# A change to a kernel

A Trainium2 kernel in raw Bass. Each change is traced through the code before it is run; then its result is given, and at the end why.

## The inputs

The reference program's inputs, by name, type and shape:

~~~text
x: float32 [1250, 768]
src: int32 [40000]
dst: int32 [40000]
L0_gnn_W1: float32 [768, 1024]
L0_gnn_a_src1: float32 [4, 256]
L0_gnn_a_dst1: float32 [4, 256]
L0_gnn_b1: float32 [1024]
L0_gnn_g1: float32 [1024]
L0_gnn_be1: float32 [1024]
L0_gnn_Wr1: float32 [768, 1024]
L0_gnn_br1: float32 [1024]
L0_gnn_W2: float32 [1024, 768]
L0_gnn_a_src2: float32 [1, 768]
L0_gnn_a_dst2: float32 [1, 768]
L0_gnn_b2: float32 [768]
L0_gnn_g2: float32 [768]
L0_gnn_be2: float32 [768]
L0_gnn_Wr2: float32 [1024, 768]
L0_gnn_br2: float32 [768]
L0_ffn_W1: float32 [8, 768, 384]
L0_ffn_b1: float32 [8, 384]
L0_ffn_W2: float32 [8, 384, 768]
L0_ffn_b2: float32 [8, 768]
L0_ffn_Wr: float32 [768, 8]
L0_ffn_br: float32 [8]
~~~

## The kernel

This version passes the check below. Parts that the changes do not touch are left out, as marked.

~~~python
from contextlib import ExitStack
import numpy as np
import concourse.bass as bass
from concourse import mybir
F32 = mybir.dt.float32
BF16 = mybir.dt.bfloat16
I32 = mybir.dt.int32
U32 = mybir.dt.uint32
I16 = mybir.dt.int16
U16 = mybir.dt.uint16
ALU = mybir.AluOpType
ACT = mybir.ActivationFunctionType
AX = mybir.AxisListType.X
ds = bass.ds
N, D = 1250, 768
TP, NT = 125, 10
H, HC = 4, 256
C1 = H * HC
# ... lines 19 to 24 left out
KD, K1 = D // 128, C1 // 128
X2 = 2 * D
# ... lines 27 to 32 stand in the diff
MAGIC = 12582912.0
CHUNKS = [(0, 4), (4, 4), (8, 2)]
# ... lines 35 to 38 left out
HT = NT // 2
# ... lines 40 to 47 left out
class Chain:
    def __init__(self, eng, sem):
        self.eng, self.sem, self.base, self.n = eng, sem, 0, 0
    def link(self, ins):
        self.n += 1
        ins.then_inc(self.sem, 1)
        self.eng.wait_ge(self.sem, self.base + self.n)
# ... lines 55 to 57 left out
        self.base, self.n = self.kept + trip * per, 0
    def leave(self, passes):
        assert self.n == self.per, (self.n, self.per)
        self.base, self.n = self.kept + passes * self.per, 0
def gnn_ffn(nc, x, src, dst, W1, a_src1, a_dst1, b1, g1, be1, Wr1, br1, W2, a_src2, a_dst2, b2, g2, be2, Wr2,
            br2, F1, fb1, F2, fb2, Fr, fbr, out):
# ... lines 64 to 72 stand in the diff
        def sem(name):
            return ctx.enter_context(nc.semaphore(name))
        RX = region("RX", NT * D)
        RW1 = region("RW1", KD * 2 * C1)
        RC = region("RC", NT * N // 2)
# ... lines 78 to 85 stand in the diff
                v = reg[0:rows, at[0]:at[0] + words]
                at[0] += words
                assert at[0] <= reg.shape[1], (at[0], reg.shape)
                return v
            return take
        def r3(v, a):
            return v.rearrange("p (a b) -> p a b", a=a)
# ... lines 93 to 102 left out
        mv = k(2, TP)
        veps = k(1, TP)
        rstd = k(1, TP)
# ... lines 106 to 118 left out
        ix8 = k(8, TP).bitcast(U32)
# ... lines 120 to 122 left out
        acum = k(8, TP)
        posn = k(8, TP)
# ... lines 125 to 130 stand in the diff
        w1s = r3(RW1[:, 0:KD * C1], KD)
        wr1s = r3(RW1[:, KD * C1:2 * KD * C1], KD)
        xl = RXL[0:TP, :].rearrange("p (t h c) -> p t h c", t=NT, h=H)
        cnt = RC[0:TP, :].bitcast(U16).rearrange("p (m d) -> p m d", m=NT)
# ... lines 135 to 141 stand in the diff
        ohq = a(2 * (GC * TP + 1) // 2, TP).bitcast(BF16).rearrange("p (s w) -> p s w", s=2)[:, :, 0:GC * TP]
        qT = a(NCH + 16, TP)
# ... lines 144 to 164 left out
        as_bc = r3(RW1[0:TP, 0:H * N], H)
        lmt = RW1[0:TP, H * N:H * N + N // 2].bitcast(BF16).rearrange("p (m d) -> p m d", m=NT)
        jmax = [RB[0:TP, 0:N], jmax1]
        rst = RB[0:TP, N:N + C1]
        admT = RW1[0:2 * H * NT, H * N + N // 2:H * N + N // 2 + TP]
# ... lines 170 to 176 stand in the diff
        s0 = NT * 2 * DW
        hn = [RW1[0:TP, NT * H * XW:NT * H * XW + C1], RXL[0:TP, s0:s0 + C1]]
        stg = [RXL[0:TP, s0 + C1 + i * D:s0 + C1 + (i + 1) * D] for i in range(2)]
# ... lines 180 to 185 left out
        a2bc = c(2 * D, TP).rearrange("p (m c w) -> p m c w", m=2, c=2)
        xin = c(D, TP)
# ... lines 188 to 213 stand in the diff
        n_f = d(8, 1)
        incl = d(8, 1)
        one8 = d(8, 1)
        jump = d(8, 1)
        iota32 = d(32, 1)
        slot_f = r3(d(3 * 32, 1), 3)
        slot_i = r3(d(3 * 32, 1).bitcast(I32), 3)
        iscr2 = d(32, 1).bitcast(I32)
        past = r3(d(32 * (E - 1), 1), 32)
        hops = r3(d(32 * (E - 1), 1), 32)
# ... lines 224 to 237 stand in the diff
        ld_x0 = sem("ld_x0")
        ld_x = sem("ld_x")
# ... lines 240 to 289 left out
        tile_done = sem("tile_done")
        hb_kept = sem("hb_kept")
        ld_w2 = sem("ld_w2")
# ... lines 293 to 311 left out
        xs_zeroed = sem("xs_zeroed")
# ... lines 313 to 323 left out
        row2_done = sem("row2_done")
        norm2_done = sem("norm2_done")
# ... lines 326 to 332 stand in the diff
        router_done = sem("router_done")
        top_ready = sem("top_ready")
        rank_done = sem("rank_done")
        pos_ready = sem("pos_ready")
# ... lines 337 to 343 stand in the diff
        xs_loaded = sem("xs_loaded")
        xs_turned = sem("xs_turned")
# ... lines 346 to 351 left out
        mm2_done = sem("mm2_done")
        y_ready = sem("y_ready")
# ... lines 354 to 362 stand in the diff
            if m == NT - 1:
                eng.wait_ge(tile_done, HT * (p + 1))
            else:
                eng.wait_ge(row_step, (NT - 1) * p + m + 1)
        def rows(eng, o, i, s):
            eng.dma_start(o[0:112], i[0:112]).then_inc(s, 16)
            eng.dma_start(o[112:TP], i[112:TP]).then_inc(s, 16)
        @block.sync
        def _(sp):
# ... lines 372 to 378 left out
            rows(sp, xall[:, 1:NT, :], x_t[1:NT].rearrange("t p d -> p t d"), ld_x)
            sp.dma_start(abc[:, 0, :], a_src1.rearrange("h c -> (h c)")[None, :].to_broadcast([128, C1])).then_inc(ld_a, 16)
            sp.dma_start(abc[:, 1, :], a_dst1.rearrange("h c -> (h c)")[None, :].to_broadcast([128, C1])).then_inc(ld_a, 16)
# ... lines 382 to 388 stand in the diff
                zero_rows(xs_d, t)
# ... lines 390 to 397 stand in the diff
            sp.wait_ge(adm_stored, 16)
            for h in range(1, H):
                for half in range(2):
                    sp.dma_start(rrow[h].rearrange("p (e q d) -> p e q d", e=2, q=2)[:, half],
                                 adm_d[:, h].rearrange("q t d -> q (t d)")[None, :, half * HN:(half + 1) * HN]
                                 .to_broadcast([TP, 2, HN])).then_inc(rrow_loaded[h], 16)
# ... lines 404 to 416 stand in the diff
            sp.dma_start(br1_bc, br1[None, :].to_broadcast([TP, C1])).then_inc(ld_br1, 16)
            rows(sp, rsb, res1_d[0], res_loaded)
            sp.wait_ge(tile_done, HT * PASSES)
            sp.dma_start(xin, br2[None, :].to_broadcast([TP, D])).then_inc(ld_off, 16)
            for m, w in enumerate((a_src2, a_dst2)):
                sp.dma_start(a2bc[:, m].rearrange("p c w -> p (c w)"), w.to_broadcast([TP, D])).then_inc(ld_a2, 16)
# ... lines 423 to 442 left out
            for m, w in enumerate((b2, g2)):
                sp.dma_start(bia2[:, m, :], w[None, :].to_broadcast([TP, D])).then_inc(ld_d, 16)
# ... lines 445 to 453 stand in the diff
                sp.wait_ge(xr_stored[i], 32 * HT)
                load_xr(i)
            sp.wait_ge(res2_done, NT)
            load_expert(0)
            load_expert(1)
            sp.wait_ge(prob2_ready, NT)
            sp.dma_start(fb2_bc.rearrange("p (e f) -> p e f", e=E), fb2[None].to_broadcast([128, E, D])).then_inc(ld_fb, 16)
            for t in range(NT):
                if t == NT - 1:
# ... lines 463 to 495 stand in the diff
            g = nc.gpsimd
# ... lines 497 to 499 left out
            g.affine_select(out=ident, in_=ident, compare_op=ALU.not_equal, fill=1.0, base=0, pattern=[[-1, 128]],
                            channel_multiplier=1).then_inc(ident_ready, 1)
            pool.wait_ge(ident_ready, 1)
            pool.wait_ge(var_ready, 1)
            g.tensor_tensor(rstd, veps, mhalf, ALU.pow).then_inc(rstd_ready, 1)
# ... lines 505 to 520 left out
            own.link(g.affine_select(out=upper, in_=upper, compare_op=ALU.is_gt, fill=0.0, base=0,
                                     pattern=[[1, TP]], channel_multiplier=-1))
            own.link(g.tensor_scalar(negib, ident[0:TP, 0:TP], NEG, None, ALU.mult))
            own.link(g.iota(iscr[:, 128:136], pattern=[[1, 8]], base=0, channel_multiplier=0))
# ... lines 525 to 530 stand in the diff
                g.tensor_tensor(rstd, veps, mhalf, ALU.pow).then_inc(rstd_ready, 1)
            pool.wait_ge(wa1_ready, 1)
            g.memset(xl[:, :, :, HC:XW], 1.0).then_inc(ones_ready, 1)
            with pool.Fori(0, NT) as t:
                pool.wait_ge(var_ready, t + NT + 1)
                g.tensor_tensor(rstd, veps, mhalf, ALU.pow).then_inc(rstd_ready, 1)
            pool.wait_ge(tile_done, HT * PASSES)
            g.memset(xl2[:, :, 0:1, D2:DW], 1.0).then_inc(ones2_ready, 1)
            for i in range(2):
                pool.wait_ge(xr_stored[i], 32 * HT)
# ... lines 541 to 547 stand in the diff
                pool.wait_ge(pos_ready, t + 1)
                for m in range(2):
                    g.indirect_dma_start(out=xs_d, out_offset=bass.IndirectOffsetOnAxis(ap=pos_all[:, t, m:m + 1], axis=0),
                                         in_=xfr[t % 2], in_offset=None).then_inc(rows_sent, 16)
            for t in range(NT):
                for m in range(2):
                    pool.wait_ge(var_ready, 2 * NT + 2 * t + m + 1)
                    g.tensor_tensor(rstd, veps, mhalf, ALU.pow).then_inc(rstd_ready, 1)
# ... lines 556 to 587 stand in the diff
            own = Chain(dve, dve_own)
            def norm_stats(t):
# ... lines 590 to 593 left out
                v.tensor_scalar(veps, mv[:, 1:2], EPS, None, ALU.add).then_inc(var_ready, 1)
            def norm_apply(t):
# ... lines 596 to 598 left out
                v.tensor_scalar(xn[t % 2], xall[:, t, :], mv[:, 0:1], rstd, ALU.subtract, ALU.mult).then_inc(xn_ready, 1)
# ... lines 600 to 611 left out
            v.tensor_tensor(gbc, ones[0:EG, None, 0:NW].to_broadcast([EG, 2 * CG, NW]),
                            gmm[:, :, None].to_broadcast([EG, 2 * CG, NW]), ALU.mult).then_inc(edges_ready, 1)
# ... lines 614 to 658 left out
            def wa1_part(k0, k1):
                for i in range(k0 * 2 * H, k1 * 2 * H):
# ... lines 661 to 663 left out
                    v.tensor_tensor_reduce(
                        out=jnk[:, i % 3, :], in0=w1s[:, kk, h * HC:(h + 1) * HC], in1=abc[:, m, h * HC:(h + 1) * HC],
                        scale=1.0, scalar=0.0, op0=ALU.mult, op1=ALU.add,
                        accum_out=wa1[:, kk, m * H + h:m * H + h + 1]).then_inc(wa1_step, 1)
# ... lines 668 to 687 left out
            for t in range(NT):
                for h in range(H):
# ... lines 690 to 696 left out
                    v.tensor_tensor_reduce(out=jmax[i % 2], in0=as_bc[:, h, :], in1=PSA[0:TP, LM[t % 2]:LM[t % 2] + N],
                                           scale=1.0, scalar=3 * NEG, op0=ALU.add, op1=ALU.max,
                                           accum_out=mx[:, h, t:t + 1]).then_inc(max_step, 1)
# ... lines 700 to 754 left out
            def as2(t):
                dve.wait_ge(proj_kept, 2 * t + 2)
                for m, col in enumerate((as2c, ad2c)):
                    last = v.tensor_tensor_reduce(
                        out=jas2[:, t % 2, m],
                        in0=xl2[:, t, :, 0:D2], in1=a2bc[:, m], scale=1.0, scalar=0.0, op0=ALU.mult, op1=ALU.add,
                        accum_out=col[:, t:t + 1])
# ... lines 762 to 790 left out
            for t in range(NT):
# ... lines 792 to 796 left out
                v.tensor_tensor_reduce(out=jmax2[:, t % 2, :], in0=as2_bc, in1=PSA[0:TP, LM2[t % 2]:LM2[t % 2] + N], scale=1.0,
                                       scalar=3 * NEG, op0=ALU.add, op1=ALU.max,
                                       accum_out=mx[:, 0, t:t + 1]).then_inc(max2_step, 1)
# ... lines 800 to 807 left out
            for m in range(NT):
                dve.wait_ge(exp2_ready, m + 1)
                v.tensor_tensor(p2[m], p2[m], e2b, ALU.max).then_inc(exp2_joined, 1)
                dve.wait_ge(exp2_joined, m + 1)
                v.scalar_tensor_tensor(p2[m], p2[m], 2.0, cnt[:, m, :], ALU.min, ALU.mult).then_inc(prob2_ready, 1)
                if m == 2:
                    res_out(NT - 1)
            def d_stats(row):
# ... lines 816 to 819 left out
                v.tensor_scalar(veps, mv[:, 1:2], EPS, None, ALU.add).then_inc(var_ready, 1)
            def d_norm(t):
# ... lines 822 to 826 left out
                for m, c in enumerate((c0, c1)):
                    last = v.scalar_tensor_tensor(hb2[b][:, m * D2:(m + 1) * D2], ps[c][0:TP, 0:D2], rden2[:, b:b + 1],
                                                  bia2[:, 0, m * D2:(m + 1) * D2], ALU.mult, ALU.add)
                last.then_inc(norm2_done, 1)
                dve.wait_ge(norm2_done, t + 1)
# ... lines 832 to 842 stand in the diff
                b = t % 2
                dve.wait_ge(rstd_ready, 2 * NT + 2 * t + 2)
# ... lines 845 to 871 stand in the diff
            dve.wait_ge(ld_wr, 32)
# ... lines 873 to 889 left out
            own.link(v.tensor_tensor(past, iota32[:, :, None].to_broadcast([1, 32, E - 1]),
                                     incl[:, None, 0:E - 1].to_broadcast([1, 32, E - 1]), ALU.is_ge))
            own.link(v.tensor_tensor(hops, past, jump[:, None, 0:E - 1].to_broadcast([1, 32, E - 1]), ALU.mult))
            v.tensor_reduce(slot_f[:, 0, :], past, AX, ALU.add)
            own.link(v.tensor_reduce(slot_f[:, 1, :], hops, AX, ALU.add))
            own.link(v.scalar_tensor_tensor(slot_f[:, 1, :], iota32, 128.0, slot_f[:, 1, :], ALU.mult, ALU.add))
            own.link(v.tensor_scalar(slot_f[:, 1, :], slot_f[:, 1, :], float(E * CAP - 128), None, ALU.min))
            own.link(v.tensor_copy(slot_f[:, 2, 0:8], incl))
            own.link(v.tensor_scalar(slot_f[:, 2, 8:9], incl[:, 7:8], -1.0, None, ALU.add))
            v.tensor_copy(slot_i, slot_f).then_inc(slots_ready, 1)
            dve.wait_ge(slots_ready, 1)
# ... lines 901 to 918 stand in the diff
            add_b1(0)
            with dve.Fori(1, total) as n:
# ... lines 921 to 941 stand in the diff
            def xt_keep(t):
                act.wait_ge(xt_turned, t + 1)
                s.copy(xTt[t][:, 0:4, :].rearrange("p a b -> p (a b)"), ps[6][:, 0:4 * TP]).then_inc(xt_ready, 1)
                s.copy(xTt[t][:, 4:6, :].rearrange("p a b -> p (a b)"), ps[7][:, 0:2 * TP]).then_inc(xt_ready, 1)
            def dense_keep(t, j):
                act.wait_ge(dense_done, 2 * t + j + 1)
                s.copy(xl[:, t, 2 * j:2 * j + 2, 0:HC], r3(ps[j][0:TP, :], 2)).then_inc(dense_act, 1)
            def hist_keep(w):
                act.wait_ge(hist_done, w + 1)
                s.copy(cnt[:, :, w * WD:(w + 1) * WD], r3(ps[2 + w % 2][0:TP, 0:NT * WD], NT)).then_inc(hist_kept, 1)
            def small_keep(t):
                act.wait_ge(small_done, t + 1)
                s.copy(as_ad[:, t, :], ps[5][0:TP, 400:408]).then_inc(small_kept, 1)
# ... lines 955 to 969 left out
            def mask(t):
# ... lines 971 to 974 left out
                s.activation(lmt, cnt[:, :, t * TP:(t + 1) * TP], ACT.Relu, bias=ones[0:TP, 0:1],
                             scale=-1.0).then_inc(lmt_ready, 1)
            def res_keep(n):
# ... lines 978 to 981 left out
                s.copy(rst[:, j * 512:(j + 1) * 512], ps[j][0:TP, :]).then_inc(res1_kept, 1)
# ... lines 983 to 986 left out
            for h in range(H):
                for c, (b0, nb) in enumerate(CHUNKS):
                    i = 3 * h + c
                    act.wait_ge(asb_done, i + 1)
                    s.copy(as_bc[:, h, b0 * TP:(b0 + nb) * TP], ps[2 + i % 3][0:TP, 0:nb * TP]).then_inc(asb_kept, 1)
# ... lines 992 to 999 left out
            def rrow_keep(c):
                act.wait_ge(rrow_done, c + 1)
                s.copy(rrow[0][:, c * 500:(c + 1) * 500], ps[5 + c % 3][0:TP, 0:500]).then_inc(rrow_kept, 1)
# ... lines 1003 to 1015 left out
            def hb_keep(p, i):
                n = HT * p + i
                act.wait_ge(tile_done, n + 1)
                s.copy(hb[:, (p % 2) * HT + i, p // 2, :], ps[n % 7][0:TP, 0:XW]).then_inc(hb_kept, 1)
            def h1_keep(t):
                for m in range(2):
                    act.wait_ge(h1_turned, 2 * t + m + 1)
                    s.copy(h1T[t % 3][:, 4 * m:4 * m + 4, :], r3(ps[5 + m][:, 0:4 * TP], 4)).then_inc(h1_kept, 1)
            def proj_keep(t):
                for m in range(2):
                    act.wait_ge(proj_done, 2 * t + m + 1)
                    s.copy(xl2[:, t, m, 0:D2], ps[m][0:TP, 0:D2]).then_inc(proj_kept, 1)
# ... lines 1028 to 1031 left out
            s.copy(admT, ps[7][0:2 * H * NT, 0:TP]).then_inc(admT_ready, 1)
# ... lines 1033 to 1053 left out
            def mask2(t):
                if t >= 2:
                    act.wait_ge(lm2_done, t - 1)
                s.activation(lmt2[:, t % 2], cnt[:, :, t * TP:(t + 1) * TP], ACT.Relu, bias=ones[0:TP, 0:1],
                             scale=-1.0).then_inc(lmt2_ready, 1)
# ... lines 1059 to 1061 left out
            for c, (b0, nb) in enumerate(CHUNKS):
                act.wait_ge(asb2_done, c + 1)
                s.copy(as2_bc[:, b0 * TP:(b0 + nb) * TP], ps[c][0:TP, 0:nb * TP]).then_inc(asb2_kept, 1)
            for t in range(2, NT):
                mask2(t)
            for c in range(5):
                act.wait_ge(rrow2_done, c + 1)
                s.copy(r2row[:, c * 500:(c + 1) * 500], ps[RR2[c]][0:TP, 0:500]).then_inc(rrow2_kept, 1)
            act.wait_ge(rrow2_kept, 5)
            for m in range(NT):
# ... lines 1072 to 1076 left out
                s.activation(e2b, r2row[:, N:2 * N], ACT.Exp, bias=as2_sl[:, m:m + 1]).then_inc(exp2_ready, 1)
            for t in range(NT):
# ... lines 1079 to 1090 stand in the diff
            def h_keep(n):
                act.wait_ge(h_turned, n + 1)
# ... lines 1093 to 1117 stand in the diff
            tr = nc.tensor.transpose
            idt = ident[0:TP, 0:TP]
# ... lines 1120 to 1143 left out
            def hist(w):
# ... lines 1145 to 1152 left out
                with pe.Fori(0, trips) as r:
                    pe.wait_ge(onehot_ready[b], pe.snap(off + r + 1))
# ... lines 1155 to 1164 left out
            for b in range(2):
                pe.sem_inc(onehot_free[b], 1)
# ... lines 1167 to 1354 left out
            def d_route(t):
                pe.wait_ge(xf_ready, t + 1)
# ... lines 1357 to 1390 left out
            for t in (NT - 2, NT - 1):
                if t == NT - 1:
                    d_route(t)
                d_logits(t)
# ... lines 1395 to 1402 stand in the diff
                pe.wait_ge(xs_loaded, 16 * (n + 1))
                if not (isinstance(n, int) and n == 0):
                    pe.wait_ge(xs_kept, 2 * n)
                for kk in range(KD):
# ... lines 1407 to 1414 stand in the diff
                    pe.wait_ge(h_added, n)
                for kk in range(KD):
                    last = mm(ps[2][:, 0:FI], xsT[:, kk, :], wbuf[:, ds(w0 + kk * FI, FI)], start=(kk == 0),
                              stop=(kk == KD - 1))
                last.then_inc(mm1_done, 1)
            def mm2(n):
                e = expert(n)
                w0 = pe.snap((e % WRING) * WE + KD * FI, min_val=0, max_val=WRING * WE)
                pe.wait_ge(h_kept, n + 1)
                if not (isinstance(n, int) and n == 0):
                    pe.wait_ge(y_ready, n)
                for kk in range(KF):
                    for c in range(2):
                        last = mm(ps[4 + c][:, 0:384], hT[:, kk, :], wbuf[:, ds(w0 + kk * D + c * 384, 384)],
                                  start=(kk == 0), stop=(kk == KF - 1))
                last.then_inc(mm2_done, 1)
            def h_turn(n):
                pe.wait_ge(h_ready, n + 1)
                if not (isinstance(n, int) and n == 0):
                    pe.wait_ge(h_kept, n)
                for kk in range(KF):
                    last = tr(ps[3][:, kk * 128:(kk + 1) * 128], gb[:, kk * 128:(kk + 1) * 128], ident)
# ... lines 1437 to 1442 stand in the diff
                mm1(n)
# ... lines 1444 to 1464 left out
~~~

## The check

Each version is built for the chip and then run in the instruction-level simulator with its race detector on. The run must end, and the outputs must be finite and agree with the reference within bounds. A version can fail by a data race, a semaphore race, a deadlock, NaN or inf, wrong values, a read of memory that it has not written, or a refusal by the build. The simulator fills memory that was never written with NaN and refuses most reads of bytes that still belong to an earlier tile.

## Change 1, to the kernel above

~~~diff
--- before.py
+++ after.py
@@ -27,6 +27,8 @@
 E, FI = 8, 384
 KF = FI // 128
 CAP = 1280
+XR = D + 1 + E
+NONE = 1 << 20
 NEG = -1.0e30
 EPS = 1e-5
 SLOPE = 0.2
@@ -64,9 +66,8 @@
     res1_d = nc.dram_tensor("res1_d", (NT, TP, C1), F32, kind="Internal").ap()
     xr_d = nc.dram_tensor("xr_d", (NT, TP, D), F32, kind="Internal").ap()
     adm_d = nc.dram_tensor("adm_d", (2, H, NT, TP), F32, kind="Internal").ap()
-    x1_d = nc.dram_tensor("x1_d", (NT, TP, D), F32, kind="Internal").ap()
-    xs_d = nc.dram_tensor("xs_d", (E * CAP, D), F32, kind="Internal").ap()
-    ys_d = nc.dram_tensor("ys_d", (E * CAP, D), F32, kind="Internal").ap()
+    xs_d = nc.dram_tensor("xs_d", (E * CAP, XR), F32, kind="Internal").ap()
+    out_t = out.rearrange("(t p) d -> t p d", p=TP)
     with ExitStack() as ctx:
         def region(name, words):
             return ctx.enter_context(nc.sbuf_tensor(name, [128, words], F32))
@@ -78,8 +79,8 @@
         RW2X = region("RW2X", K1 * X2 + NT * H * XW)
         RW2 = RW2X[:, 0:K1 * X2]
         RXL = RW2X[:, K1 * X2:K1 * X2 + NT * H * XW]
-        RB = region("RB", 3 * C1)
-        RK = region("RK", 1340)
+        RB = region("RB", 3 * C1 + 16)
+        RK = region("RK", 1324)
         def carver(reg):
             at = [0]
             def take(words, rows=128):
@@ -125,6 +126,11 @@
         jnk8 = k(8, TP)
         posf = k(2, TP)
         fbr_bc = k(8, TP)
+        nmx = k(2, TP)
+        gsum = k(2, TP)
+        gex = r3(k(2 * 8, TP), 2)
+        lgk = r3(k(2 * 8, TP), 2)
+        tok = k(NT, TP).bitcast(I32)
         wr_sb = r3(k(KD * E), KD)
         xall = r3(RX[0:TP, :], NT)
         xTt = [r3(RX[:, t * D:t * D + KD * TP], KD) for t in range(NT)]
@@ -135,7 +141,7 @@
         abc = r3(RXL[:, 8 * H * XW:8 * H * XW + 2 * C1], 2)
         xn = [RB[0:TP, i * D:(i + 1) * D] for i in range(2)]
         jnk = r3(RB[:, 2 * D:3 * D], 3)
-        zrow = RB[:, 3 * D:4 * D]
+        zrow = RB[:, 3 * D:3 * D + XR]
         a = carver(RW2)
         ohk_w = a(GC * NT * WD, TP)
         ohk = ohk_w.bitcast(BF16).rearrange("p (s c q) -> p s c q", s=2, c=GC)
@@ -170,7 +176,7 @@
         rrow = [RW2[0:TP, 0:2 * N]] + [RX[0:TP, i * 2 * N:(i + 1) * 2 * N] for i in range(3)]
         ering = RW2[0:TP, K1 * D:K1 * D + EBUF * N].rearrange("p (s q d) -> p s q d", s=EBUF, q=2)
         hb = RW1[0:TP, 0:NT * H * XW].rearrange("p (t h c) -> p t h c", t=NT, h=H)
-        bia = r3(RB[0:TP, :], 3)
+        bia = r3(RB[0:TP, 0:3 * C1], 3)
         w2s = r3(RW2[:, 0:K1 * D], K1)
         wr2s = r3(RW2[:, K1 * D:2 * K1 * D], K1)
         off2 = RW1[0:TP, 2 * KD * C1 - D:2 * KD * C1]
@@ -188,26 +194,20 @@
         lmt2 = RW1[0:TP, 4 * N:5 * N].bitcast(BF16).rearrange("p (s m d) -> p s m d", s=2, m=NT)
         jas2 = RW1[0:TP, 0:4 * D].rearrange("p (s m c w) -> p s m c w", s=2, m=2, c=2)
         jmax2 = r3(RW1[0:TP, 2 * N:4 * N], 2)
-        r2row = RX[0:TP, 0:2 * N]
-        p2 = [RW1[0:TP, m * N:(m + 1) * N] for m in range(NT - 1)] + [RX[0:TP, 2 * N:3 * N]]
-        as2_bc = RX[0:TP, 3 * N + 2 * D:4 * N + 2 * D]
+        c = carver(RX)
+        r2row = c(2 * N, TP)
+        p2 = [RW1[0:TP, m * N:(m + 1) * N] for m in range(NT - 1)] + [c(N, TP)]
+        xr = [c(D, TP), RB[0:TP, 2 * D:3 * D]]
+        xfr = [c(XR, TP), RB[0:TP, 3 * D:3 * D + XR]]
+        as2_bc = c(N, TP)
         e2b = as2_bc
-        hb2 = [RX[0:TP, 4 * N + 2 * D:4 * N + 3 * D]]
-        xr = [RX[0:TP, 3 * N:3 * N + D], RB[0:TP, 2 * D:3 * D]]
-        xfr = [RX[0:TP, 3 * N + D:3 * N + 2 * D], RB[0:TP, 3 * D:4 * D]]
+        hb2 = [c(D, TP)]
         bia2 = r3(RB[0:TP, 0:2 * D], 2)
-        x1 = r3(RX[0:TP, :], NT)
         WE = KD * FI + KF * D
         WRING = 4
         wbuf = RW2X[:, 0:WRING * WE]
         d = carver(RXL[:, s0:NT * H * XW])
-        lg_all = r3(d(NT * 8, TP), NT)
-        mx_all = r3(d(NT * 8, TP), NT)
-        gex = r3(d(NT * 8, TP), NT)
-        gw_all = r3(d(NT * 2, TP), NT)
         pos_all = r3(d(NT * 2, TP).bitcast(U32), NT)
-        gsum = d(NT, TP)
-        lg8 = d(8, TP)
         mx8 = d(8, TP)
         pausep = d(1, 1)
         cnt_f = d(8, 1)
@@ -224,14 +224,18 @@
         xfT = r3(d(KD * TP), KD)
         hb2.append(d(D, TP))
         f = carver(RW1)
-        xs = f(D)
+        xs = f(XR)
         xsT = r3(f(KD * 128), KD)
         gb = f(FI)
         hT = r3(f(KF * 128), KF)
         yb = f(D)
+        fb2g = f(D)
+        TR = 4
+        tgr = f(TR * (1 + E))
+        tgr_i = tgr.bitcast(I32)
+        gate_now = f(1)
+        tok_now = f(1).bitcast(I32)
         fb1_bc = f(E * FI)
-        YG = 8
-        yg = RW2[0:TP, 0:YG * 2 * D].rearrange("p (s m d) -> p s m d", s=YG, m=2)
         fb2_bc = RC[:, 0:E * D]
         PSA = ctx.enter_context(nc.psum_tensor("PSA", [128, 8 * 512], F32))
         ps = [PSA[:, i * 512:(i + 1) * 512] for i in range(8)]
@@ -326,7 +330,6 @@
         xr_loaded = [sem(f"xr_loaded{i}") for i in range(2)]
         x1_ready = sem("x1_ready")
         x1_stored = [sem(f"x1_stored{i}") for i in range(2)]
-        x1_loaded = sem("x1_loaded")
         xf_ready = sem("xf_ready")
         xf_turned = sem("xf_turned")
         xf_kept = sem("xf_kept")
@@ -337,7 +340,6 @@
         rows_sent = sem("rows_sent")
         count_done = sem("count_done")
         slots_ready = sem("slots_ready")
-        w_first = [sem(f"w_first{i}") for i in range(WRING)]
         w_in = [sem(f"w_in{i}") for i in range(E)]
         w_ready = sem("w_ready")
         ld_fb = sem("ld_fb")
@@ -354,9 +356,10 @@
         y_stored = sem("y_stored")
         gate_arg = sem("gate_arg")
         gate_exp = sem("gate_exp")
-        y_gathered = [sem(f"y_gathered{t}") for t in range(NT)]
-        combined = sem("combined")
-        out_stored = sem("out_stored")
+        tg_kept = sem("tg_kept")
+        gate_set = sem("gate_set")
+        tok_kept = sem("tok_kept")
+        bias_ready = sem("bias_ready")
         block = ctx.enter_context(nc.Block())
         def step_wait(eng, i):
             p, m = divmod(i, NT)
@@ -382,7 +385,7 @@
             sp.dma_start(wr1s, Wr1.rearrange("(k p) c -> p k c", p=128)).then_inc(ld_wr1, 16)
             def zero_rows(rows_d, i):
                 sp.dma_start(rows_d.rearrange("(p a) d -> p a d", p=128)[:, 8 * i:8 * i + 8, :],
-                             zrow[:, None, :].to_broadcast([128, 8, D])).then_inc(xs_zeroed, 16)
+                             zrow[:, None, :].to_broadcast([128, 8, XR])).then_inc(xs_zeroed, 16)
             sp.wait_ge(consts, 1)
             for t in range(NT):
                 sp.wait_ge(dense_act, 2 * t + 2)
@@ -390,8 +393,6 @@
             for t in range(NT):
                 sp.wait_ge(res1_kept, 2 * t + 2)
                 rows(sp, res1_d[t], rst, res1_stored)
-                if t % 2:
-                    zero_rows(ys_d, t // 2)
             sp.wait_ge(res1_stored, 32 * NT)
             sp.wait_ge(admT_ready, 1)
             sp.dma_start(adm_d.rearrange("q h t d -> (q h t) d"), admT).then_inc(adm_stored, 16)
@@ -404,13 +405,9 @@
             sp.dma_start(wr_sb, Fr.rearrange("(k p) e -> p k e", p=128)).then_inc(ld_wr, 16)
             sp.dma_start(fbr_bc, fbr[None, :].to_broadcast([TP, E])).then_inc(ld_wr, 16)
             sp.dma_start(off2, be2[None, :].to_broadcast([TP, D])).then_inc(ld_off, 16)
-            for i in range(HT):
-                sp.wait_ge(tile_done, HT * i + 1)
-                zero_rows(ys_d, HT + i)
-                if i == 2:
-                    sp.wait_ge(tile_done, HT * 2)
-                    sp.dma_start(w2s, W2.rearrange("(k p) c -> p k c", p=128)).then_inc(ld_w2, 16)
-            sp.wait_ge(xs_zeroed, 2 * NT * 16)
+            sp.wait_ge(tile_done, HT * 2)
+            sp.dma_start(w2s, W2.rearrange("(k p) c -> p k c", p=128)).then_inc(ld_w2, 16)
+            sp.wait_ge(xs_zeroed, NT * 16)
             for m, w in enumerate((b1, g1, be1)):
                 sp.dma_start(bia[:, m, :], w[None, :].to_broadcast([TP, C1])).then_inc(ld_bias, 16)
             sp.wait_ge(tile_done, HT * 6)
@@ -445,9 +442,9 @@
             def load_expert(e):
                 w0 = (e % WRING) * WE
                 sp.dma_start(wbuf[:, w0:w0 + KD * FI].rearrange("p (k f) -> p k f", k=KD),
-                             F1[e].rearrange("(k p) f -> p k f", p=128)).then_inc(w_first[e], 16)
+                             F1[e].rearrange("(k p) f -> p k f", p=128)).then_inc(w_in[e], 16)
                 sp.dma_start(wbuf[:, w0 + KD * FI:w0 + WE].rearrange("p (k f) -> p k f", k=KF),
-                             F2[e].rearrange("(k p) f -> p k f", p=128)).then_inc(w_first[e], 16)
+                             F2[e].rearrange("(k p) f -> p k f", p=128)).then_inc(w_in[e], 16)
             def load_xr(t):
                 rows(sp, xr[t % 2], xr_d[t], xr_loaded[t % 2])
             for i in range(2):
@@ -463,33 +460,29 @@
                     sp.wait_ge(row2_done, NT)
                     sp.dma_start(fb1_bc.rearrange("p (e f) -> p e f", e=E),
                                  fb1[None].to_broadcast([128, E, FI])).then_inc(ld_fb, 16)
-                    load_expert(2)
-                    load_expert(3)
                 sp.wait_ge(x1_ready, t + 1)
-                rows(sp, x1_d[t], xr[t % 2], x1_stored[t % 2])
+                rows(sp, out_t[t], xr[t % 2], x1_stored[t % 2])
                 if t + 2 < NT:
                     sp.wait_ge(x1_stored[t % 2], 32 * (t // 2 + 1))
                     sp.wait_ge(xf_ready, t + 1)
                     load_xr(t + 2)
-            sp.wait_ge(x1_ready, NT)
+            for e in range(2):
+                sp.wait_ge(w_in[e], 32)
+                sp.sem_inc(w_ready, 1)
+            sp.wait_ge(rows_sent, 32 * NT)
+            sp.dma_start(xs, xs_d[0:128, :]).then_inc(xs_loaded, 16)
+            load_expert(2)
+            load_expert(3)
             sp.wait_ge(slots_ready, 1)
-            sp.wait_ge(rows_sent, 32 * NT)
-            total = sp.value_load(slot_i[0:1, 2, 7:8], min_val=1, max_val=27)
-            def slot_row(n):
-                return sp.value_load(slot_i[0:1, 1, ds(n, 1)], min_val=0, max_val=E * CAP - 128)
-            sp.dma_start(xs, xs_d[ds(slot_row(0), 128), :]).then_inc(xs_loaded, 16)
-            sp.wait_ge(xs_turned, 1)
-            sp.dma_start(xs, xs_d[ds(slot_row(1), 128), :]).then_inc(xs_loaded, 16)
+            for e in range(2, E):
+                if e >= WRING:
+                    used = sp.value_load(slot_i[0:1, 2, e - WRING:e - WRING + 1], min_val=0, max_val=27)
+                    sp.wait_ge(mm2_done, used)
+                    load_expert(e)
+                sp.wait_ge(w_in[e], 32)
+                sp.sem_inc(w_ready, 1)
             for i in range(2):
                 sp.wait_ge(x1_stored[i], 32 * HT)
-            rows(sp, x1, x1_d.rearrange("t p d -> p t d"), x1_loaded)
-            with sp.Fori(1, total) as n:
-                sp.wait_ge(xs_turned, n + 1)
-                sp.dma_start(xs, xs_d[ds(slot_row(n + 1), 128), :]).then_inc(xs_loaded, 16)
-            with sp.Fori(0, NT) as t:
-                sp.wait_ge(combined, t + 1)
-                rows(sp, out.rearrange("(t p) d -> t p d", p=TP)[t], x1[:, t, :], out_stored)
-            sp.wait_ge(out_stored, 32 * NT)
         @block.gpsimd
         def _(pool):
             own = Chain(pool, pool_own)
@@ -525,6 +518,8 @@
             own.link(g.tensor_copy(iota8, iscr[:, 128:136]))
             own.link(g.tensor_scalar(base8, iota8, float(CAP), None, ALU.mult))
             own.link(g.memset(zrow, 0.0))
+            own.link(g.iota(zrow[:, D:D + 1].bitcast(I32), pattern=[[1, 1]], base=NONE, channel_multiplier=0))
+            own.link(g.iota(tok, pattern=[[TP, NT]], base=0, channel_multiplier=1))
             g.memset(acum, 0.0).then_inc(consts, 1)
             with pool.Fori(1, NT) as t:
                 pool.wait_ge(var_ready, t + 1)
@@ -541,7 +536,7 @@
             own.link(g.iota(iscr2, pattern=[[1, 32]], base=0, channel_multiplier=0))
             own.link(g.tensor_copy(iota32, iscr2))
             own.link(g.memset(one8, 1.0))
-            pool.wait_ge(xs_zeroed, 2 * NT * 16)
+            pool.wait_ge(xs_zeroed, NT * 16)
             def scatter(t):
                 if t:
                     pool.wait_ge(rows_sent, 32 * t)
@@ -556,32 +551,29 @@
                 if t:
                     scatter(t - 1)
             scatter(NT - 1)
-            def load_expert(e):
-                w0 = (e % WRING) * WE
-                pool.dma_start(wbuf[:, w0:w0 + KD * FI].rearrange("p (k f) -> p k f", k=KD),
-                               F1[e].rearrange("(k p) f -> p k f", p=128)).then_inc(w_in[e], 16)
-                pool.dma_start(wbuf[:, w0 + KD * FI:w0 + WE].rearrange("p (k f) -> p k f", k=KF),
-                               F2[e].rearrange("(k p) f -> p k f", p=128)).then_inc(w_in[e], 16)
-            pool.wait_ge(rows_sent, 32 * NT)
             pool.wait_ge(slots_ready, 1)
-            for e in range(E):
-                if e >= WRING:
-                    used = pool.value_load(slot_i[0:1, 2, e - WRING:e - WRING + 1], min_val=0, max_val=27)
-                    pool.wait_ge(mm2_done, used)
-                    own.link(g.tensor_tensor(pausep, one8[:, 0:1], one8[:, 0:1], ALU.mult))
-                    load_expert(e)
-                pool.wait_ge((w_first if e < WRING else w_in)[e], 32)
-                pool.sem_inc(w_ready, 1)
+            for i in range(2):
+                pool.wait_ge(x1_stored[i], 32 * HT)
+            def keep_tok(n):
+                at = pool.snap((n % TR) * (1 + E), min_val=0, max_val=(TR - 1) * (1 + E))
+                pool.wait_ge(tg_kept, n + 1)
+                if not (isinstance(n, int) and n == 0):
+                    pool.wait_ge(y_stored, n * 16)
+                g.tensor_copy(tok_now, tgr_i[:, ds(at, 1)]).then_inc(tok_kept, 1)
+                pool.wait_ge(tok_kept, n + 1)
+            def add_rows(n):
+                pool.wait_ge(y_ready, n + 1)
+                g.indirect_dma_start(out=out, out_offset=bass.IndirectOffsetOnAxis(ap=tok_now, axis=0), in_=yb,
+                                     in_offset=None, bounds_check=N - 1, oob_is_err=False,
+                                     compute_op=ALU.add).then_inc(y_stored, 16)
             total = pool.value_load(slot_i[0:1, 2, 7:8], min_val=1, max_val=27)
+            keep_tok(0)
+            add_rows(0)
+            with pool.Fori(1, total) as n:
+                keep_tok(n)
+                add_rows(n)
             pool.wait_ge(y_stored, total * 16)
             own.link(g.tensor_tensor(pausep, one8[:, 0:1], one8[:, 0:1], ALU.mult))
-            for t in range(NT):
-                if t >= YG:
-                    pool.wait_ge(combined, t - YG + 1)
-                for m in range(2):
-                    g.indirect_dma_start(out=yg[:, t % YG, m, :], out_offset=None, in_=ys_d,
-                                         in_offset=bass.IndirectOffsetOnAxis(ap=pos_all[:, t, m:m + 1], axis=0)
-                                         ).then_inc(y_gathered[t], 16)
         @block.vector
         def _(dve):
             v = nc.vector
@@ -832,11 +824,10 @@
                 d_stats(hb2[b])
             def d_x1(t):
                 b = t % 2
+                own.link(v.scalar_tensor_tensor(hb2[b], hb2[b], mv[:, 0:1], bia2[:, 1, :], ALU.subtract, ALU.mult))
                 dve.wait_ge(rstd_ready, 2 * NT + 2 * t + 1)
-                own.link(v.tensor_scalar(hb2[b], hb2[b], mv[:, 0:1], rstd, ALU.subtract, ALU.mult))
-                own.link(v.tensor_tensor(hb2[b], hb2[b], bia2[:, 1, :], ALU.mult))
                 dve.wait_ge(xr_loaded[b], 32 * (t // 2 + 1))
-                v.tensor_tensor(xr[b], hb2[b], xr[b], ALU.add).then_inc(x1_ready, 1)
+                v.scalar_tensor_tensor(xr[b], hb2[b], rstd, xr[b], ALU.mult, ALU.add).then_inc(x1_ready, 1)
                 dve.wait_ge(x1_ready, t + 1)
                 d_stats(xr[b])
             def d_xf(t):
@@ -845,27 +836,32 @@
                 if t >= 2:
                     dve.wait_ge(rows_sent, 32 * (t - 1))
                     dve.wait_ge(xf_turned, t - 1)
-                v.tensor_scalar(xfr[b], xr[b], mv[:, 0:1], rstd, ALU.subtract, ALU.mult).then_inc(xf_ready, 1)
+                v.tensor_scalar(xfr[b][:, 0:D], xr[b], mv[:, 0:1], rstd, ALU.subtract, ALU.mult).then_inc(xf_ready, 1)
             def d_top(t):
+                b = t % 2
                 dve.wait_ge(router_done, t + 1)
-                own.link(v.tensor_tensor(lg8, ps[7][0:TP, 256:264], fbr_bc, ALU.add))
+                own.link(v.tensor_tensor(lgk[:, b, :], ps[7][0:TP, 256:264], fbr_bc, ALU.add))
                 v.memset(pause, 0.0)
-                own.link(v.max(mx8, lg8))
+                own.link(v.max(mx8, lgk[:, b, :]))
                 v.memset(pause, 0.0)
-                own.link(v.max_index(ix8, mx8, lg8))
-                v.tensor_copy(lg_all[:, t, :], lg8)
-                v.tensor_copy(mx_all[:, t, :], mx8)
+                own.link(v.max_index(ix8, mx8, lgk[:, b, :]))
                 own.link(v.tensor_copy(ixf, ix8))
                 v.tensor_scalar(oh[:, 0, :], iota8, ixf[:, 0:1], None, ALU.is_equal)
                 own.link(v.tensor_scalar(oh[:, 1, :], iota8, ixf[:, 1:2], None, ALU.is_equal))
                 v.tensor_tensor(ohs, oh[:, 0, :], oh[:, 1, :], ALU.add).then_inc(top_ready, 1)
+                v.tensor_scalar(nmx[:, b:b + 1], mx8[:, 0:1], -1.0, None, ALU.mult).then_inc(gate_arg, 1)
             def d_pos(t):
+                b = t % 2
                 dve.wait_ge(rank_done, t + 1)
                 own.link(v.tensor_tensor(posn, ps[7][0:TP, 272:280], base8, ALU.add))
                 own.link(v.tensor_tensor(acum, acum, ohs, ALU.add))
                 for m in range(2):
                     own.link(v.tensor_tensor(jnk8, oh[:, m, :], posn, ALU.mult))
                     own.link(v.tensor_reduce(posf[:, m:m + 1], jnk8, AX, ALU.add))
+                dve.wait_ge(gate_exp, t + 1)
+                own.link(v.reciprocal(gsum[:, b:b + 1], gsum[:, b:b + 1]))
+                v.tensor_scalar(xfr[b][:, D + 1:XR], gex[:, b, :], gsum[:, b:b + 1], None, ALU.mult)
+                v.tensor_copy(xfr[b][:, D:D + 1].bitcast(I32), tok[:, t:t + 1])
                 v.tensor_copy(pos_all[:, t, :], posf).then_inc(pos_ready, 1)
                 dve.wait_ge(pos_ready, t + 1)
             dve.wait_ge(ld_d, 32)
@@ -901,18 +897,21 @@
             def expert(n):
                 return dve.value_load(slot_i[0:1, 0, ds(n, 1)], min_val=0, max_val=E - 1)
             def add_b1(n):
-                e = expert(n)
+                if isinstance(n, int) and n == 0:
+                    e = 0
+                else:
+                    e = expert(n)
                 dve.wait_ge(mm1_done, n + 1)
                 if not (isinstance(n, int) and n == 0):
                     dve.wait_ge(h_turned, n)
                 v.tensor_tensor(gb, ps[2][:, 0:FI], fb1_bc[:, ds(e * FI, FI)], ALU.add).then_inc(h_added, 1)
             def add_b2(n):
-                e = expert(n)
                 dve.wait_ge(mm2_done, n + 1)
+                dve.wait_ge(bias_ready, n + 1)
                 dve.wait_ge(y_stored, n * 16)
                 for m in range(2):
-                    last = v.tensor_tensor(yb[:, m * 384:(m + 1) * 384], ps[4 + m][:, 0:384],
-                                           fb2_bc[:, ds(e * D + m * 384, 384)], ALU.add)
+                    last = v.scalar_tensor_tensor(yb[:, m * 384:(m + 1) * 384], ps[4 + m][:, 0:384], gate_now,
+                                                  fb2g[:, m * 384:(m + 1) * 384], ALU.mult, ALU.add)
                 last.then_inc(y_ready, 1)
             dve.wait_ge(ld_fb, 32)
             total = dve.value_load(slot_i[0:1, 2, 7:8], min_val=1, max_val=27)
@@ -921,21 +920,6 @@
                 add_b1(n)
                 add_b2(n - 1)
             add_b2(dve.value_load(slot_i[0:1, 2, 8:9], min_val=0, max_val=26))
-            mxb = mx_all[:, :, 0:1].to_broadcast([TP, NT, 8])
-            own.link(v.tensor_tensor(gex, lg_all, mxb, ALU.subtract))
-            v.tensor_tensor(gw_all, mx_all[:, :, 0:2], mx_all[:, :, 0:1].to_broadcast([TP, NT, 2]),
-                            ALU.subtract).then_inc(gate_arg, 1)
-            dve.wait_ge(gate_exp, 2)
-            own.link(v.tensor_reduce(gsum, gex, AX, ALU.add))
-            own.link(v.reciprocal(gsum, gsum))
-            own.link(v.tensor_tensor(gw_all, gw_all, gsum[:, :, None].to_broadcast([TP, NT, 2]), ALU.mult))
-            dve.wait_ge(x1_loaded, 32)
-            for t in range(NT):
-                dve.wait_ge(y_gathered[t], 32)
-                own.link(v.scalar_tensor_tensor(x1[:, t, :], yg[:, t % YG, 0, :], gw_all[:, t, 0:1], x1[:, t, :], ALU.mult,
-                                                ALU.add))
-                v.scalar_tensor_tensor(x1[:, t, :], yg[:, t % YG, 1, :], gw_all[:, t, 1:2], x1[:, t, :], ALU.mult,
-                                       ALU.add).then_inc(combined, 1)
         @block.scalar
         def _(act):
             s = nc.scalar
@@ -1079,12 +1063,35 @@
                 act.wait_ge(xf_turned, t + 1)
                 s.copy(xfT[:, 0:4, :], r3(ps[3][:, 0:4 * TP], 4)).then_inc(xf_kept, 1)
                 s.copy(xfT[:, 4:6, :], r3(ps[7][:, 0:2 * TP], 2)).then_inc(xf_kept, 1)
+                act.wait_ge(gate_arg, t + 1)
+                s.activation(gex[:, t % 2, :], lgk[:, t % 2, :], ACT.Exp, bias=nmx[:, t % 2:t % 2 + 1],
+                             accum_out=gsum[:, t % 2:t % 2 + 1]).then_inc(gate_exp, 1)
+            def tg_at(n):
+                if isinstance(n, int):
+                    return (n % TR) * (1 + E)
+                return act.snap((n % TR) * (1 + E), min_val=0, max_val=(TR - 1) * (1 + E))
             def xs_keep(n):
                 act.wait_ge(xs_turned, n + 1)
                 if not (isinstance(n, int) and n == 0):
                     act.wait_ge(mm1_done, n)
                 s.copy(xsT[:, 0:4, :], r3(ps[0][:, 0:512], 4)).then_inc(xs_kept, 1)
                 s.copy(xsT[:, 4:6, :], r3(ps[1][:, 0:256], 2)).then_inc(xs_kept, 1)
+                at = tg_at(n)
+                s.copy(tgr[:, ds(at, 1 + E)].bitcast(I32), xs[:, D:XR].bitcast(I32)).then_inc(tg_kept, 1)
+            def load_xs(n):
+                row = act.value_load(slot_i[0:1, 1, ds(n, 1)], min_val=0, max_val=E * CAP - 128)
+                act.wait_ge(xs_turned, n)
+                act.wait_ge(tg_kept, n)
+                act.dma_start(xs, xs_d[ds(row, 128), :]).then_inc(xs_loaded, 16)
+            def bias2(n):
+                e = act.value_load(slot_i[0:1, 0, ds(n, 1)], min_val=0, max_val=E - 1)
+                at = act.snap(tg_at(n) + e + 1, min_val=1, max_val=TR * (1 + E) - 1)
+                if not (isinstance(n, int) and n == 0):
+                    act.wait_ge(y_ready, n)
+                act.wait_ge(tg_kept, n + 1)
+                s.copy(gate_now, tgr[:, ds(at, 1)]).then_inc(gate_set, 1)
+                act.wait_ge(gate_set, n + 1)
+                s.activation(fb2g, fb2_bc[:, ds(e * D, D)], ACT.Copy, scale=gate_now).then_inc(bias_ready, 1)
             def gelu(n):
                 act.wait_ge(h_added, n + 1)
                 s.activation(gb, gb, ACT.Gelu).then_inc(h_ready, 1)
@@ -1093,25 +1100,23 @@
                 if not (isinstance(n, int) and n == 0):
                     act.wait_ge(mm2_done, n)
                 s.copy(hT, r3(ps[3][:, 0:FI], KF)).then_inc(h_kept, 1)
-            def y_store(n):
-                row = act.value_load(slot_i[0:1, 1, ds(n, 1)], min_val=0, max_val=E * CAP - 128)
-                act.wait_ge(y_ready, n + 1)
-                act.dma_start(ys_d[ds(row, 128), :], yb).then_inc(y_stored, 16)
+            xs_keep(0)
             act.wait_ge(slots_ready, 1)
             total = act.value_load(slot_i[0:1, 2, 7:8], min_val=1, max_val=27)
-            xs_keep(0)
+            load_xs(1)
             gelu(0)
             xs_keep(1)
+            load_xs(2)
             h_keep(0)
             with act.Fori(1, total) as n:
                 gelu(n)
+                bias2(n - 1)
                 xs_keep(n + 1)
+                load_xs(n + 2)
                 h_keep(n)
-                y_store(n - 1)
-            y_store(act.value_load(slot_i[0:1, 2, 8:9], min_val=0, max_val=26))
-            act.wait_ge(gate_arg, 1)
-            s.activation(gex, gex, ACT.Exp).then_inc(gate_exp, 1)
-            s.activation(gw_all, gw_all, ACT.Exp).then_inc(gate_exp, 1)
+            bias2(act.value_load(slot_i[0:1, 2, 8:9], min_val=0, max_val=26))
+            act.wait_ge(xs_loaded, act.snap(total * 16 + 32))
+            s.copy(gate_now[0:1], one8[0:1, 0:1])
         @block.tensor
         def _(pe):
             mm = nc.tensor.matmul
@@ -1395,8 +1400,6 @@
                 d_rank(t)
             pe.wait_ge(pos_ready, NT)
             mm(ps[7][0:1, 0:8], ones[0:TP, 0:1], acum, start=True, stop=True).then_inc(count_done, 1)
-            pe.wait_ge(slots_ready, 1)
-            total = pe.value_load(slot_i[0:1, 2, 7:8], min_val=1, max_val=27)
             def expert(n):
                 return pe.value_load(slot_i[0:1, 0, ds(n, 1)], min_val=0, max_val=E - 1)
             def xs_turn(n):
@@ -1407,8 +1410,8 @@
                     last = tr(ps[kk // 4][:, (kk % 4) * 128:(kk % 4 + 1) * 128], xs[:, kk * 128:(kk + 1) * 128], ident)
                 last.then_inc(xs_turned, 1)
             def mm1(n):
-                e = expert(n)
-                w0 = pe.snap((e % WRING) * WE, min_val=0, max_val=(WRING - 1) * WE)
+                e = 0 if isinstance(n, int) and n == 0 else expert(n)
+                w0 = 0 if isinstance(n, int) and n == 0 else pe.snap((e % WRING) * WE, min_val=0, max_val=(WRING - 1) * WE)
                 pe.wait_ge(w_ready, e + 1)
                 pe.wait_ge(xs_kept, 2 * n + 2)
                 if not (isinstance(n, int) and n == 0):
@@ -1437,6 +1440,8 @@
                 last.then_inc(h_turned, 1)
             xs_turn(0)
             mm1(0)
+            pe.wait_ge(slots_ready, 1)
+            total = pe.value_load(slot_i[0:1, 2, 7:8], min_val=1, max_val=27)
             xs_turn(1)
             h_turn(0)
             with pe.Fori(1, total) as n:
~~~

### Trace

1. The hunks in order.
- XR = 768+1+8 = 777 and NONE = 1048576 are added. `x1_d` and `ys_d` go, `xs_d` rows widen to XR, and `out_t` is a view of `out`.
- RB is 3088 words, RK 1324. RK gains nmx, gsum, gex, lgk, tok. zrow is RB 2304:3081.
- RX is carved anew (r2row, p2, xr, xfr, as2_bc, hb2). `d` loses the gate arrays. RW1 gains fb2g, tgr, gate_now, tok_now.
- Semaphores tg_kept, gate_set, tok_kept, bias_ready are added. w_first, combined, y_gathered, x1_loaded, out_stored go.
- sync: ys zeroing goes, x1 is stored to `out`, expert loads move here, first xs load is fixed at row 0.
- gpsimd: token ids, then one accumulating scatter per slot into `out`.
- vector: d_x1 reordered, per-tile gates, add_b2 uses gate_now and fb2g, final combine goes.
- scalar: gate Exp, tg copy, load_xs, bias2, and a closing copy into gate_now.
- tensor: slot 0 starts before slots_ready.

2. Space. Words: RX 7680, RW1 12288, RC 6250, RW2X 12288+10280 (XW = 257, as `xl[..., HC:XW]` suggests), RB 3088, RK 1324: 53198, or 212792 bytes, against about 208 KiB. The old sum was equal (3072+1340 = 4412 = 3088+1324). RX takes 2500+1250+768+777+1250+768 = 7313 of 7680. RW1 takes 777+768+384+384+768+768+36+2+3072 = 6959. RK gains 46 words while shrinking 16; the other `k` lines are left out, so its assert cannot be evaluated.

3. Is zrow intact until the zeroing ends? xn ends at 1536, jnk at 2304, rst at 2274. bia is loaded after `sp.wait_ge(xs_zeroed, NT * 16)`, with exactly ten increments of 16. The gpsimd scatter waits on the same value. Closed.

4. Row tails. d_pos(t) writes `xfr[b][:, D + 1:XR]` and column D before the `pos_ready` increment, on the in-order vector queue, and the scatter waits `pos_ready`. For t=2, xfr[0] was released by `rows_sent` >= 32 in d_xf. The Exp input lgk[b] is linked before gate_arg, and `dve.wait_ge(gate_exp, t + 1)` covers gex and gsum. Does that cycle? Scalar handles xf(t), then gate(t). gate_arg(t) needs logits(t), which need xf_kept(t), already given. xfT has one buffer, so logits(t) must precede turn t+1. No cycle is visible.

5. d_x1: the product (hb−mean)·g, linked, then ·rstd + xr. Same value as before. mv was read for veps earlier on the same queue, and rstd is still waited for before its use. Closed.

6. Integer words. At worst `s.copy(tgr[...].bitcast(I32), xs[:, D:XR].bitcast(I32))` passes through fp32 inside ScalarE. Tokens and NONE are below 2^24, hence exact. In that case gate patterns near 2^30 would lose about six low bits, relative error around 4e-6. Too small for wrong values.

7. xs loads. sync loads 0, scalar loads 1 and 2, and the loop for n=1..total−1 loads n+2, so the last is total+1 (at most 28, inside 32 slots). That is total+2 loads, matching the final wait `total * 16 + 32`. load_xs(1) waits xs_turned 1 and tg_kept 1, so both readers of xs are finished. Each later load issues after the previous one was consumed, so increments do not mix. Slot 0 uses row 0 and expert 0.

8. Weights. Expert 2 spans 9216:13824 and overlaps xl2; it loads after rows_sent 320, hence after row 2 work. Experts 4 to 7 wait mm2_done against the inclusive tile count of e−4. w_in[e] has two increments of 16 and a wait of 32. w_ready is raised in order. Closed.

9. The tgr ring. At n=3, xs_keep(4) overwrites slot 0. bias2(2) has waited y_ready 2, meaning add_b2(1) finished, which waited y_stored 16, so scatter 0 and keep_tok(0) are over. At n=10, xs_keep(11) overwrites slot 3, entry 7: y_ready 9 implies add_b2(8), which waited y_stored 128, entries 0 to 7. Closed.

10. Accumulation. gpsimd waits both `x1_stored[i]` at 160 before any add. keep_tok(n) waits y_stored 16n, so tok_now is free and successive accumulates are ordered. Within a tile of one expert a token occurs once. The Trainium skill's DMA page warns about repeated indices and about overlapping accumulates; neither arises for real tokens. NONE exceeds the bounds check and is to be dropped.

11. bias2(n) inside the loop. The gate_now and fb2g writes wait `y_ready` >= n, so add_b2(n−1) has read the previous values. `gate_set` orders the copy before the scaled Copy, and bias_ready orders both before add_b2(n). fb2_bc: vector waited ld_fb 32 before h_added, which scalar waited in gelu. Closed for every n up to total−1.

12. The tail of the scalar stream:
`bias2(act.value_load(slot_i[0:1, 2, 8:9], ...))`
`act.wait_ge(xs_loaded, act.snap(total * 16 + 32))`
`s.copy(gate_now[0:1], one8[0:1, 0:1])`
This copy writes gate_now in partition 0. Who still reads it? Vector's final add_b2(total−1) passes `gate_now` as the scalar of both scalar_tensor_tensor instructions. Is that read ordered before the write?

13. Take total = 14. bias2(13) waits y_ready 13, which covers add_b2(12) only. It writes the gate and raises bias_ready to 14. The wait that follows is xs_loaded >= 256. Its last load is load_xs(15), issued in loop trip 13 after xs_turned 15. That load depends on xs_turn(14) and tg_kept 15, neither of which depends on add_b2(13). add_b2(13) waits mm2_done 14, bias_ready 14 and y_stored 208, then raises y_ready to 14. Nothing in the scalar tail waits y_ready 14. The write and the read of partition 0 of gate_now are therefore unordered, and this holds for any total.

14. Timing does not help. After bias_ready 14 the scalar queue may issue the copy at once, while vector is just released or still waits for mm2(13). The copy would put 1.0 in place of the gate of row 0. The detector should report the pair even if the values survive.

15. Remaining places. mm1(0) writes ps[2], xs_turn(0) writes ps[0] and ps[1], and the slot arithmetic reads ps[7]; the banks differ. one8 is written long before. `ACT.Copy` with a per-partition scale agrees with ScalarE's affine form in the Trainium skill.

16. Weighing. The unordered write of `gate_now[0:1]` against the last add_b2 exists on every schedule. The unseen RK total and the builder's view of the scatter remain possible but unsupported. The forecast is a data race on gate_now at the end of the expert loop.

Verdict before the run: it fails with a data race (chance of passing: 8 in 100).

### Result

The version failed with a data race.

~~~text
RaceCondition: Single-core race (core 0)
WRITE(RW1) without proper synchronization with prior op READ(RW1) which is Activation instruction #635, but this WRITE is only synchronized with Activation instructions through #634.
Prior Instruction I-7191 : ACT Activation out=[dt.float32@RW1_set+3081:[[12288, 128], [1, 768]]] in=[dt.float32@RC_set:R[Activation_tmp_7189][[6250, 128], [1, 768]], 0, dt.float32@RW1_set+3885:[[12288, 128], [1, 1]], 0] func=ActivationFunctionType.Copy  update:S[bias_ready]++1
Current Instruction I-7197 : ACT TensorCopy wait:S[xs_loaded]>=R[Activation_tmp_7194] out=[dt.float32@RW1_set+3885:[[12288, 1], [1, 1]]] in=[dt.float32@RW2X_set+20041:[[22568, 1], [1, 1]]] 
~~~

## Trying a fix

Steps 12 to 14 name the right write but another reader. In RW1, fb2g starts at word 3081, tgr at 3849, and gate_now at 3849 + 36 = 3885. I-7191 is the scaled Copy of `bias2`, which reads word 3885 and raises bias_ready. I-7197 is the new line `s.copy(gate_now[0:1], one8[0:1, 0:1])`, which writes partition 0 of that word. Both run on ScalarE, but queue order alone does not order them for the check. The wait on gate_set reaches only #634, and xs_loaded depends on loads, not on this Copy. The final `add_b2` reads the same word, also unordered. A repair that keeps this write must order both readers before it. Waiting for y_ready at `total` does so, since the last `add_b2` waited for bias_ready; waiting for bias_ready alone would leave the vector read open.

~~~diff
--- before.py
+++ after.py
@@ -1116,4 +1116,5 @@
                 h_keep(n)
             bias2(act.value_load(slot_i[0:1, 2, 8:9], min_val=0, max_val=26))
+            act.wait_ge(y_ready, total)
             act.wait_ge(xs_loaded, act.snap(total * 16 + 32))
             s.copy(gate_now[0:1], one8[0:1, 0:1])
~~~

The last `add_b2` raises y_ready to `total` after waiting for bias_ready, so both readers of gate_now precede the closing copy. In the loop, `bias2(n)` already relies on y_ready at n in the same way. No deadlock is visible, because everything ScalarE gives to the last slot comes before this wait. No space changes. The remaining risk is a fault the race hid, such as the accumulating scatter or the final values, so passing is likely but not certain. Chance of passing: 84 in 100.

The patched version passed the check.

The pass confirms that waiting for y_ready at `total` orders every read of gate_now before the closing copy; it was not run on a chip. The patch cures the fault and keeps the whole change. The risk named in the forecast, the accumulating scatter and the final values, did not show in this check. No printed line shows a second place to mend.

## Why change 1 failed

For the check, a ScalarE copy's write must be synchronized with an earlier compute instruction's read of the same bytes, even on its own engine.

Before the change, gate_now and this closing copy did not exist. Inside the new loop, the next `bias2(n)` is protected by its wait for `y_ready` >= n: `add_b2(n-1)` raises it only after waiting for `bias_ready` >= n.

On a chip the pair on ScalarE alone may be harmless, since the Trainium skill's page on PSUM calls that engine's queue strict FIFO. The final `add_b2` reads on another engine, though, so 1.0 could take the place of row 0's gate (not run).

The trace in hindsight. The forecast was right. Steps 12 and 13 decided it: the tail copy waits only for `xs_loaded`, 256 for total 14, while `add_b2(13)` may still be pending. That pair is real in the code, but it is not the one reported.

Step 14 is false in "The detector should report the pair": the reported reader is scalar's own Activation, not vector's `add_b2`. The trace asked in step 12 who still reads the word and missed that nearest reader.

The patched version still writes `gate_now`, but only after `y_ready` has reached `total`. The unseen RK total in step 2 is settled too: the carver's assert runs while the kernel is built, and the failing version had already reached the race detector. The pass also shows that the accumulating scatter of step 10 gives values within the bounds of the check.

To carry over. When a copy is added after a loop into a buffer the loop used, list every outstanding reader of it, the same engine's last instruction included, and check that the wait in front of the copy covers each. A DMA count that none of those readers feeds covers none.
